# State-space layer, quantised context product and expert-weighted feed-forward

A Trainium2 kernel in Tile, and a series of changes to it. Each change is traced through the code, then its result is given.

The kernel steps through `order`, a software pipeline in which a Tile or State is projected at step s, convolved at s + 1, and a Tile's heads are computed at s + 2, or at s + 3 when it waits for its pair. The Tensor engine does the projections, transposes and head products into single-bank PSUM tiles. The Scalar engine evaluates activations and copies, the Vector engine runs the convolutions, decay scans and multiplies by `dt`, and GpSimd forms weight sums and the masks `mT`. Every buffer is a tagged pool tile with a fixed number of slots, and a slot passes to the next tile of its tag once all accessors of the present holder are done. After the loop, the rows are normalised, multiplied by the stored quantised matrices `kvq` and sent through the expert-weighted feed-forward part.

## The inputs

The reference program's inputs, by name, type and shape:

~~~text
x: float32 [2, 256, 512]
ctx_4096: float32 [2, 512, 512]
L0_attn_norm_w: float32 [512]
L0_attn_in_proj_w: float32 [18560, 512]
L0_attn_conv_w: float32 [10240, 4]
L0_attn_conv_b: float32 [10240]
L0_attn_dt_bias: float32 [128]
L0_attn_A_log: float32 [128]
L0_attn_Dp: float32 [128]
L0_attn_gnorm_w: float32 [8192]
L0_attn_out_proj_w: float32 [512, 8192]
L0_xattn_x1_scale: float32 [1]
L0_xattn_x1_zp: float32 [1]
L0_xattn_x2_scale: float32 [1]
L0_xattn_x2_zp: float32 [1]
L0_ffn_W: float32 [512, 512]
L0_ffn_b: float32 [512]
L0_ffn_A: float32 [512, 32]
L0_ffn_Bmat: float32 [32, 512]
L0_ffn_LiMEs: float32 [8, 32]
~~~

## The kernel

This version passes the check below. Parts that the changes do not touch are left out, as marked.

~~~python
from contextlib import ExitStack
import concourse.bass as bass
import concourse.tile as tile
from concourse import bass_isa, mybir
from concourse._compat import with_exitstack
F32 = mybir.dt.float32
AF = mybir.ActivationFunctionType
ALU = mybir.AluOpType
AX = mybir.AxisListType
PSUM = bass.MemoryType.PSUM
P = 128
NB = 2
NT = 4
T = NT * P
S = T // NB
D = 512
KD = D // P
NG = 8
GJ = 8
HD = 64
DI = NG * GJ * P
NE = 8
RANK = 32
NA = T // 2
NR = T + NB * P
WARMUP = 20
ROUND = 12582912.0
GATE0, HID0, B0, C0, DT0 = 0, 64, 128, 136, 144
def power(nc, pool, var, n, name):
    r0 = pool.tile([P, n], F32, tag="rs_r0", name=f"r0_{name}")
    ex = pool.tile([P, n], F32, tag="rs_ex", name=f"ex_{name}")
    nc.gpsimd.memset(ex[:], -0.5)
    nc.gpsimd.tensor_tensor(r0[:], var, ex[:], ALU.pow)
    return r0
def newton(engine, pool, out, r0, var, n, name):
    t0 = pool.tile([P, n], F32, tag="rs_t0", name=f"t0_{name}")
    engine.tensor_tensor(t0[:], r0[:], r0[:], ALU.mult)
    engine.tensor_tensor(t0[:], t0[:], var, ALU.mult)
    engine.tensor_scalar(t0[:], t0[:], -0.5, 1.5, ALU.mult, ALU.add)
    engine.tensor_tensor(out, r0[:], t0[:], ALU.mult)
# ... lines 41 to 66 left out
):
# ... lines 68 to 70 left out
    const = ctx.enter_context(tc.tile_pool(name="const", bufs=1))
    wpool = ctx.enter_context(tc.tile_pool(name="weights", bufs=4))
    small = ctx.enter_context(tc.tile_pool(name="small", bufs=2))
    acc = const.tile([P, NT, D], F32, name="acc")
    nc.scalar.preload_act_table_set("natural_log_exp_and_others")
    for t in range(NT):
        nc.sync.dma_start(out=acc[:, t, :], in_=x[t * P : (t + 1) * P, :])
    ones = const.tile([P, P], F32, name="ones")
    ident = const.tile([P, P], F32, name="ident")
    nw = const.tile([P, KD], F32, name="nw")
    nc.sync.dma_start(out=nw[:], in_=norm_w)
    dtb = const.tile([P, 1], F32, name="dtb")
    alog = const.tile([P, 1], F32, name="alog")
    cw = const.tile([P, 80, 4], F32, name="cw")
    cb = const.tile([P, 80], F32, name="cb")
    ncw = const.tile([P, NG, 4], F32, name="ncw")
    gw = const.tile([P, NG * GJ], F32, name="gw")
    dsk = const.tile([P, NG * GJ], F32, name="dsk")
    sc = const.tile([P, 4], F32, name="sc")
    rsc = const.tile([P, 4], F32, name="rsc")
    hT = const.tile([P, KD, T], F32, name="hT")
    dt = const.tile([P, NT, P], F32, name="dt")
    dram = ctx.enter_context(tc.tile_pool(name="scratch", bufs=1, space=bass.MemoryType.DRAM))
    decays = dram.tile([P, NR], F32, name="decays")
    kvq = dram.tile([NB * 2, P, 2, D], F32, name="kvq")
    main = ctx.enter_context(ExitStack())
    ps_y = main.enter_context(tc.tile_pool(name="ps_y", bufs=1, space=PSUM))
    ps_misc = main.enter_context(tc.tile_pool(name="ps_misc", bufs=1, space=PSUM))
    ps_seed = main.enter_context(tc.tile_pool(name="ps_seed", bufs=1, space=PSUM))
    ps_out = main.enter_context(tc.tile_pool(name="ps_out", bufs=1, space=PSUM))
    pool = main.enter_context(tc.tile_pool(name="main", bufs=2))
    proj = ctx.enter_context(ExitStack())
    ps_proj = proj.enter_context(tc.tile_pool(name="ps_proj", bufs=2, space=PSUM))
    seed = ps_seed.tile([P, T], F32, tag="seed", name="seed")
    nc.vector.memset(ones[:], 1.0)
    nc.vector.tensor_tensor_scan(ident[:], ones[:], ones[:], 0.0, ALU.mult, ALU.add)
    rowno = ps_misc.tile([P, P], F32, tag="misc", name="rowno")
    nc.tensor.matmul(rowno[:], ident[0:1, :], ones[0:1, :], start=True, stop=True)
    nc.vector.tensor_tensor(ident[:], rowno[:], ident[:], ALU.is_equal)
    warmup = ps_out.tile([P, P], F32, tag="po", name="warmup")
    for n in range(WARMUP):
        nc.tensor.matmul(warmup[:], ones[:], ones[:], start=True, stop=True)
    with ExitStack() as first:
        pro = first.enter_context(tc.tile_pool(name="pro", bufs=1))
        wdt = pool.tile([P, KD, P], F32, tag="conv", name="wdt")
# ... lines 116 to 118 left out
        mv = small.tile([P, NT, 2], F32, name="mv", bufs=1)
        for t in range(NT):
            st = pro.tile([P, 6], F32, tag="st", name=f"st_{t}", bufs=2)
            nc.vector.bn_stats(st[:], acc[:, t, :])
            nc.vector.bn_aggr(mv[:, t, :], st[:])
        both = pro.tile([P, NT], F32, name="both")
        nc.vector.tensor_scalar(both[:], mv[:, :, 1], 1.0 + 1e-5, 1e-10, ALU.mult, ALU.add)
        rboth = pro.tile([P, NT], F32, name="rboth")
        r0 = pro.tile([P, NT], F32, name="r0_both")
# ... lines 128 to 130 left out
        xh = [wpool.tile([P, 2, D], F32, tag="w", name=f"xh_{n}") for n in range(2)]
        pts = []
        for b in range(NB):
            for t in range(2):
                tt = 2 * b + t
                nc.vector.tensor_scalar(
                    xh[b][:, t, :], acc[:, tt, :], mv[:, tt, 0:1], rboth[:, tt : tt + 1], ALU.subtract, ALU.mult
                )
            if b == 0:
                halves = [
                    ps.tile([P, 2, S], F32, tag=tag, name=f"pt_0_{tag}")[:]
                    for ps, tag in ((ps_misc, "misc"), (ps_y, "py"))
                ]
            else:
                halves = [
                    ps_proj.tile([P, 2, S], F32, tag=tag, name=f"pt_1_{tag}")[:] for tag in "xy"
                ]
            pts.append(halves)
            for k in range(KD):
                for t in range(2):
                    nc.tensor.transpose(
                        halves[k // 2][:, k % 2, t * P : (t + 1) * P], xh[b][:, t, k * P : (k + 1) * P], ident[:]
                    )
        pdt = ps_out.tile([P, T], F32, tag="po", name="pdt")
        for b in range(NB):
            batch = slice(b * S, (b + 1) * S)
            nc.vector.tensor_tensor(
                hT[:, 0:2, batch], pts[b][0], nw[:, 0:2].unsqueeze(2).to_broadcast([P, 2, S]), ALU.mult
            )
            for k in range(2, KD):
                nc.scalar.mul(hT[:, k, batch], pts[b][1][:, k - 2, :], nw[:, k : k + 1])
            for k in range(KD):
                nc.tensor.matmul(pdt[:, batch], wdt[:, k, :], hT[:, k, batch], start=(k == 0), stop=(k == KD - 1))
        nega = pro.tile([P, 1], F32, name="nega")
        nc.scalar.activation(nega[:], alog[:], AF.Exp)
        nc.vector.tensor_scalar(nega[:], nega[:], -1.0, None, ALU.mult)
        soft0, soft1, soft2 = (
            wpool.tile([P, 4 * T], F32, tag="wo", name=f"soft_{n}", bufs=3) for n in range(3)
# ... lines 169 to 175 left out
        nc.scalar.activation(lg, u, AF.Ln)
        nc.vector.scalar_tensor_tensor(u, u, 1.0, e, ALU.subtract, ALU.subtract)
        nc.vector.tensor_tensor(v, v, u, ALU.subtract)
        nc.vector.tensor_tensor(dth, v, lg, ALU.add)
        nc.scalar.activation(within, dth, AF.Exp, scale=nega[:])
        zeros = pro.tile([P, P], F32, name="zeros")
# ... lines 182 to 194 left out
    def dt_by_tokens():
        ptd = ps_y.tile([P, NT, P], F32, tag="py", name="ptd")
        for t in range(NT):
            nc.tensor.transpose(ptd[:, t, :], dth[:, t * P : (t + 1) * P], ident[:])
        nc.vector.tensor_copy(dt[:], ptd[:])
    res = {}
    def residual(n):
        if n == 0:
            res["var"] = small.tile([P, NT], F32, name="vare", bufs=1)
            nc.vector.tensor_scalar(res["var"][:], mv[:, :, 1], 1e-5, None, ALU.add)
            res["r0"] = power(nc, small, res["var"][:], NT, "l0")
        elif n == 1:
            res["rstd"] = small.tile([P, NT], F32, name="rstd_l0", bufs=1)
            newton(nc.gpsimd, small, res["rstd"][:], res["r0"], res["var"][:], NT, "l0")
        else:
            t = n - 2
            x1 = pool.tile([P, D], F32, tag="conv", name=f"x1_{t}")
            nc.vector.tensor_scalar(
                x1[:], acc[:, t, :], mv[:, t, 0:1], res["rstd"][:, t : t + 1], ALU.subtract, ALU.mult
            )
            nc.gpsimd.tensor_tensor(acc[:, t, :], acc[:, t, :], x1[:], ALU.add)
    def quantise(n):
        b, m = divmod(n, 2)
        w = wpool.tile([P, 2, D], F32, tag="w", name=f"kvin_{n}")
# ... lines 219 to 224 left out
        nc.vector.tensor_scalar(w[:], w[:], 255.0, ROUND, ALU.min, ALU.add)
        nc.vector.tensor_scalar(w[:], w[:], ROUND, sc[:, 3:4], ALU.subtract, ALU.subtract)
        nc.sync.dma_start(out=kvq[n], in_=w[:])
        yield
# ... lines 229 to 232 left out
    hs = const.tile([P, 4, KD // 2, S], F32, name="hs")
    t1, t2, t3, t4 = (hs[:, n] for n in range(4))
    def sum_inputs():
        nc.gpsimd.tensor_tensor(t1, h00, h01, ALU.subtract)
        nc.gpsimd.tensor_tensor(t2, h11, t1, ALU.add)
        nc.gpsimd.tensor_tensor(t3, h11, h01, ALU.subtract)
        nc.gpsimd.tensor_tensor(t4, t2, h10, ALU.subtract)
    def project(pp, w):
        for k in range(KD):
            nc.tensor.matmul(pp, w[:, k, :], hT[:, k, :], start=(k == 0), stop=(k == KD - 1))
    def multiply(out, w, h, clear=False):
        for k in range(KD // 2):
            nc.tensor.matmul(out, w[:, k, :], h[:, k, :], start=clear and k == 0, stop=(k == KD // 2 - 1), skip_group_check=True)
    def by_batch(ap):
        return ap.rearrange("p (b s) -> p b s", b=NB)
    class Conv:
        def __init__(self, dst, pvs, w, c, name):
            self.dst, self.w = dst, w
            self.a = pool.tile([P, T], F32, tag="conv", name=f"conv_{name}")
            av, n = by_batch(self.a[:]), NB // len(pvs)
            self.parts = [(av[:, i * n : (i + 1) * n], pv) for i, pv in enumerate(pvs)]
            for a, pv in self.parts:
                nc.scalar.activation(a, pv, AF.Identity, bias=cb[:, c : c + 1], scale=w[:, 3:4])
        def finish(self):
            for d in range(1, 4):
                for a, pv in self.parts:
                    nc.vector.scalar_tensor_tensor(
                        a[:, :, d:], pv[:, :, : S - d], self.w[:, 3 - d : 4 - d], a[:, :, d:], ALU.mult, ALU.add
                    )
            nc.scalar.activation(self.dst, self.a[:], AF.Silu)
    class Tile:
        def __init__(self, c):
            self.c, self.name, self.plain = c, f"{c}", c <= GJ
            self.rows = HID0 + c, GATE0 + c
            self.lT, self.mT = [], []
    class State:
        def __init__(self, g):
            self.g, self.name, self.plain = g, f"bc_{g}", g <= 1
            self.rows = B0 + g, C0 + g
    def load(z):
        z.w = wpool.tile([P, 2, KD, P], F32, tag="w", name=f"w_{z.name}")
        for n, r in enumerate(z.rows):
            nc.sync.dma_start(out=z.w[:, n], in_=in_w[r])
        if isinstance(z, Tile):
            z.dec = load_decays(z.c)
    def sum_weights(z):
        if not z.plain:
            a11, a12, a21, a22 = (z.w[:, r, h, :] for r in range(2) for h in (lo, hi))
            s = pool.tile([P, 3, KD // 2, P], F32, tag="ws", name=f"ws_{z.name}")
            s1, s2, s4 = (s[:, n] for n in range(3))
            s3 = a21
            nc.gpsimd.tensor_tensor(s1, a21, a22, ALU.add)
            nc.gpsimd.tensor_tensor(s2, s1, a11, ALU.add)
            nc.gpsimd.tensor_tensor(s3, a21, a11, ALU.add)
            nc.gpsimd.tensor_tensor(s4, s2, a12, ALU.add)
            z.a11, z.a12, z.a22, z.s1, z.s2, z.s3, z.s4 = a11, a12, a22, s1, s2, s3, s4
    def begin(z):
        if isinstance(z, State) and z.plain:
            c = ps_out.tile([P, T], F32, tag="po", name=f"c_{z.g}")
            if z.g == 0:
                b = ps_misc.tile([P, T], F32, tag="misc", name="b_0")
            else:
                b = ps_proj.tile([P, T], F32, tag="x", name=f"b_{z.g}")
            z.xy = b[:], c[:]
        else:
            z.xy = [ps_proj.tile([P, T], F32, tag=n, name=f"{n}_{z.name}")[:] for n in "xy"]
        if z.plain:
            for n in range(2):
                project(z.xy[n], z.w[:, n])
            return
        z.h0, z.h1, z.g0, z.all = (z.xy[n][:, half] for n in range(2) for half in (slice(0, S), slice(S, T)))
        multiply(z.g0, z.s3, t3, clear=True)
        multiply(z.all, z.s2, t2)
        multiply(z.h0, z.a11, h00, clear=True)
        multiply(z.h1, z.s1, t1)
    def copy_first(z):
        if not z.plain:
            z.first = pool.tile([P, 2, S], F32, tag="first", name=f"first_{z.name}", bufs=1)
            nc.scalar.copy(z.first[:, 1], z.g0)
            nc.scalar.copy(z.first[:, 0], z.h0)
    def sum_begun(z):
        if not z.plain:
            z.g1 = pool.tile([P, S], F32, tag="g1", name=f"g1_{z.name}")[:]
            u = z.first[:, 0]
            nc.vector.tensor_tensor(u, z.all, u, ALU.subtract)
            nc.vector.tensor_tensor(z.h1, z.h1, u, ALU.subtract)
            nc.vector.tensor_tensor(z.g1, z.h1, z.first[:, 1], ALU.add)
            nc.vector.tensor_tensor(z.g0, z.g0, u, ALU.subtract)
    def complete(z):
        if not z.plain:
            multiply(z.h0, z.a12, h10)
            multiply(z.h1, z.s4, h11)
            multiply(z.g0, z.a22, t4)
    def start_conv(z):
        if isinstance(z, Tile):
            z.hid = pool.tile([P, T], F32, tag="hid", name=f"hid_{z.c}", bufs=3)
            z.convs = [Conv(z.hid[:], [by_batch(z.xy[0])], cw[:, z.c], z.c, f"h_{z.c}")]
            return
        g = z.g
        z.sT = [pool.tile([P, T], F32, tag=f"{n}T", name=f"{n}T_{g}", bufs=1) for n in "bc"]
        z.convs = [Conv(z.sT[0][:], [by_batch(z.xy[0])], cw[:, 64 + g], 64 + g, f"b_{g}")]
        if z.plain:
            pvs, w = [by_batch(z.xy[1])], cw[:, 72 + g]
        else:
            pvs, w = [a.unsqueeze(1) for a in (z.g0, z.g1)], ncw[:, g]
        z.convs.append(Conv(z.sT[1][:], pvs, w, 72 + g, f"c_{g}"))
    def gates(z, half):
        if half == 0:
            z.gate = pool.tile([P, T], F32, tag="gate", name=f"gate_{z.c}", bufs=3)
        cols = slice(half * S, (half + 1) * S)
        if not z.plain:
            nc.scalar.activation(z.gate[:, cols], (z.g0, z.g1)[half], AF.Silu, scale=-1.0)
        elif half == 0:
            nc.scalar.activation(z.gate[:], z.xy[1], AF.Silu)
    def inside(g, bT, cT):
        pcb = ps_misc.tile([P, NT, P], F32, tag="misc", name=f"pcb_{g}")
        for t in range(NT):
            tok = slice(t * P, (t + 1) * P)
            nc.tensor.matmul(pcb[:, t, :], bT[:, tok], cT[:, tok], start=True, stop=True)
        inner = pool.tile([P, NT + NB, P], F32, tag="inner", name=f"inner_{g}")
        nc.scalar.copy(inner[:, 0:NT, :], pcb[:])
        return inner
    def between(g, bT, cT, inner, bank):
        ps, tag = bank
        pcr = ps.tile([P, NB, P], F32, tag=tag, name=f"pcr_{g}")
        for b in range(NB):
            tok0 = slice(b * S, b * S + P)
            tok1 = slice(b * S + P, (b + 1) * S)
            nc.tensor.matmul(pcr[:, b, :], bT[:, tok0], cT[:, tok1], start=True, stop=True)
        nc.scalar.copy(inner[:, NT : NT + NB, :], pcr[:])
    def load_decays(c):
        decs = []
        for n in range(2):
            dec = pool.tile([P, NR], F32, tag="dec", name=f"dec_{c}_{n}", bufs=5)
            loads.append(
                nc.sync.dma_start(out=dec[:], in_=decays[2 * c + n].partition_broadcast(P))
            )
            decs.append(dec)
        return decs
    def by_tokens(z, bank):
        c = z.c
        ps, tag = ((ps_misc, "misc"), (ps_y, "py"))[bank]
        pht = ps.tile([P, NT, 2, HD], F32, tag=tag, name=f"pht_{c}")
        for t in range(NT):
            nc.tensor.transpose(
                pht[:, t].rearrange("p h d -> p (h d)"), z.hid[:, t * P : (t + 1) * P], ident[:]
            )
        z.pht = pht
    def times_dt(z):
        c, pht = z.c, z.pht
        z.hc = pool.tile([P, NT, 2, HD], F32, tag="hc", name=f"hc_{c}", bufs=2)
        nc.vector.tensor_tensor(
            z.hc[:],
            pht[:],
            dt[:, :, 2 * c : 2 * c + 2].unsqueeze(3).to_broadcast([P, NT, 2, HD]),
            ALU.mult,
        )
    def decayed(z, n):
        dec = z.dec[n]
        lT = pool.tile([P, NT + NB, P], F32, tag="lT", name=f"lT_{z.c}_{n}", bufs=3)
        nc.vector.tensor_tensor_scan(
            lT[:, 0:NT, :].rearrange("p t i -> p (t i)"), dec[:, 0:T], seed[:], 0.0, ALU.mult, ALU.add
        )
        for b in range(NB):
            nc.scalar.mul(lT[:, NT + b, :], dec[:, T + b * P : T + (b + 1) * P], lT[:, 2 * b, P - 1 : P])
        z.lT.append(lT)
    def weighted(z, n, inner):
        m = pool.tile([P, NT + NB, P], F32, tag="mT", name=f"mT_{z.c}_{n}", bufs=6)
        nc.gpsimd.tensor_tensor(m[:], z.lT[n][:], inner[:], ALU.mult)
        z.mT.append(m)
    def heads(z):
        ps, tag = ((ps_y, "py"), (ps_misc, "misc"))[z.c % 2]
        z.py = ps.tile([P, T], F32, tag=tag, name=f"py_{z.c}")
        for b in range(NB):
            t, x = 2 * b, NT + b
            for s, part in enumerate((slice(t, x + 1, x - t), slice(t + 1, t + 2))):
                for n in range(2):
                    nc.tensor.matmul(
                        z.py[n * HD : (n + 1) * HD, b * S + s * P : (b + 1) * S],
                        z.hc[:, 2 * b + s, n, :],
                        z.mT[n][:, part, :],
                        start=(s == 0),
                        stop=(s == 1),
                    )
    def gated(z, sqsum, yw):
        c, hid, gate, py = z.c, z.hid, z.gate, z.py
        y = pool.tile([P, T], F32, tag="y", name=f"y_{c}", bufs=1)
        nc.vector.scalar_tensor_tensor(
            py[:], hid[:], dsk[:, c : c + 1], py[:], ALU.mult, ALU.add
        )
        nc.vector.tensor_tensor(y[:], py[:], gate[:], ALU.mult)
        if c % GJ == 0:
            nc.scalar.activation(sqsum[:], y[:], AF.Square)
        else:
            sq = pool.tile([P, T], F32, tag="sq", name=f"sq_{c}", bufs=2)
            nc.scalar.activation(sq[:], y[:], AF.Square)
            nc.gpsimd.tensor_tensor(sqsum[:], sqsum[:], sq[:], ALU.add)
        nc.scalar.mul(yw, y[:], gw[:, c : c + 1])
    def norm(o):
        g = o.g
        pss = ps_y.tile([P, NT, P], F32, tag="py", name=f"pss_{g}")
        for t in range(NT):
            nc.tensor.transpose(pss[:, t, :], o.sqsum[:, t * P : (t + 1) * P], ident[:])
        var = small.tile([P, NT], F32, tag="var", name=f"var_{g}")
        nc.vector.tensor_reduce(var[:], pss[:], AX.X, ALU.add)
        nc.vector.tensor_scalar(var[:], var[:], 1.0 / (GJ * P), 1e-5, ALU.mult, ALU.add)
        o.rstd = small.tile([P, NT], F32, tag="rstd", name=f"rstd_{g}")
        newton(nc.gpsimd, small, o.rstd[:], power(nc, small, var[:], NT, f"g{g}"), var[:], NT, f"g{g}")
    class Out:
        def __init__(self, g):
            self.g, self.plain = g, g == NG - 1
            self.yw, self.wo, self.s1, self.t1, self.banks = [], [], [], [], []
    def new_yw(o):
        o.yw.append(pool.tile([P, 2, T], F32, tag="yw", name=f"yw_{o.g}_{len(o.yw)}", bufs=8))
    def left(o, r, h):
        return [w[:, h, r * S : (r + 1) * S] for w in o.yw]
    def right(o, h, n):
        cols = slice(n * (D // 2), (n + 1) * (D // 2))
        return [w[:, i, h, cols] for w in o.wo for i in range(2)]
    def load_wo(o):
        for m in range(2):
            w = wpool.tile([P, 2, 2, D], F32, tag="wo", name=f"wo_{o.g}_{m}", bufs=3)
            r0 = (o.g * GJ + 4 * m) * P
            nc.sync.dma_start(
                out=w[:], in_=out_w[r0 : r0 + 4 * P].rearrange("(i h p) o -> p i h o", p=P, h=2)
            )
            o.wo.append(w)
    def sum_s1s3(o, k):
        w = o.yw[k]
        s1 = pool.tile([P, S], F32, tag="s1", name=f"s1_{o.g}_{k}", bufs=5)
        nc.gpsimd.tensor_tensor(s1[:], w[:, 0, S:T], w[:, 1, S:T], ALU.add)
        nc.gpsimd.tensor_tensor(w[:, 0, S:T], w[:, 0, 0:S], w[:, 0, S:T], ALU.subtract)
        o.s1.append(s1[:])
    def sum_s2(o, k):
        w = o.yw[k]
        nc.gpsimd.tensor_tensor(w[:, 0, 0:S], o.s1[k], w[:, 0, 0:S], ALU.subtract)
    def sum_s4(o, k):
        w = o.yw[k]
        nc.gpsimd.tensor_tensor(w[:, 1, 0:S], w[:, 1, 0:S], w[:, 0, 0:S], ALU.subtract)
    def sum_t1(o, m):
        w = o.wo[m]
        t1 = pool.tile([P, 2, S], F32, tag="t1", name=f"t1_{o.g}_{m}")
        nc.gpsimd.tensor_tensor(t1[:], w[:, :, 0, S:D], w[:, :, 0, 0:S], ALU.subtract)
        o.t1.append(t1)
    def sum_t2(o, m):
        w = o.wo[m]
        nc.gpsimd.tensor_tensor(w[:, :, 0, 0:S], w[:, :, 1, S:D], o.t1[m][:], ALU.subtract)
    def sum_t3(o, m):
        w = o.wo[m]
        nc.gpsimd.tensor_tensor(w[:, :, 0, S:D], w[:, :, 1, S:D], w[:, :, 0, S:D], ALU.subtract)
    def sum_t4(o, m):
        w = o.wo[m]
        nc.gpsimd.tensor_tensor(w[:, :, 1, 0:S], w[:, :, 0, 0:S], w[:, :, 1, 0:S], ALU.subtract)
    usual_sums = {
        -4: [(sum_s1s3, 0)],
# ... lines 488 to 495 left out
    last_sums = {n + (n >= 4): of for n, of in usual_sums.items()}
    turns_of_sums = [usual_sums] * (NG - 2) + [last_sums]
    def block(o, lhs, rhs, name, split):
        o.po = ps_out.tile([P, 2, S], F32, tag="po", name=f"{name}_{o.g}")
        for t in range(2):
            if t == split:
                yield
            for k in range(GJ // 2):
                nc.tensor.matmul(
                    o.po[:, t, :], lhs[k][:, t * P : (t + 1) * P], rhs[k], start=(k == 0), stop=(k == GJ // 2 - 1)
                )
    def add_block(o, r, n):
        cols = slice(n * (D // 2), (n + 1) * (D // 2))
        for t in range(2):
            tt = 2 * r + t
            nc.vector.scalar_tensor_tensor(
                acc[:, tt, cols], o.po[:, t, :], o.rstd[:, tt : tt + 1], acc[:, tt, cols], ALU.mult, ALU.add
            )
    def seventh(o, m, split):
        sub, add = ALU.subtract, ALU.add
        early = o.g == NG - 2
        split = 1 if split else None
        if m == 0:
            yield from block(o, left(o, 0, 0), right(o, 0, 0), "m1", split)
            o.u = pool.tile([P, 2, S], F32, tag="ou", name=f"ou_{o.g}", bufs=1)
# ... lines 521 to 530 left out
        elif m == 3:
            yield from block(o, o.s1, [t[:, i] for t in o.t1 for i in range(2)], "m5", split)
            o.u4 = pool.tile([P, 2, S], F32, tag="ou4", name=f"ou4_{o.g}", bufs=1)
# ... lines 534 to 550 left out
    def project_out(o, t, tiles):
        for j in tiles:
            nc.tensor.matmul(
                o.banks[t],
                o.yw[j // 2][:, j % 2, t * P : (t + 1) * P],
                o.wo[j // 4][:, j // 2 % 2, j % 2, :],
                start=(j == 0),
                stop=(j == GJ - 1),
            )
    def add_out(o, t):
        nc.vector.scalar_tensor_tensor(
            acc[:, t, :], o.banks[t], o.rstd[:, t : t + 1], acc[:, t, :], ALU.mult, ALU.add
        )
    last = main.enter_context(tc.tile_pool(name="last", bufs=1))
    fa = last.tile([P, KD, RANK], F32, name="fa")
    lim = last.tile([NE, RANK], F32, name="lim")
    limT = last.tile([RANK, NE], F32, name="limT")
    fb8 = last.tile([P, NE], F32, name="fb8")
    s12 = last.tile([P, 1], F32, name="s12")
    mzp = last.tile([P, 1], F32, name="mzp")
    mhalf = last.tile([P, 1], F32, name="mhalf")
    warm = last.tile([P, 1], F32, name="warm")
# ... lines 573 to 586 left out
    def scales():
        nc.vector.tensor_scalar(ncw[:], cw[:, 72:80], -1.0, None, ALU.mult)
        nc.vector.reciprocal(rsc[:, 0:1], sc[:, 0:1])
        nc.vector.reciprocal(rsc[:, 2:3], sc[:, 2:3])
        nc.vector.tensor_tensor(s12[:], sc[:, 0:1], sc[:, 2:3], ALU.mult)
        nc.gpsimd.memset(mhalf[:], -0.5)
    def load_last():
        fbm = pool.tile([P, D], F32, tag="cT", name="fbm", bufs=1)
        ends["fbm"] = fbm
        nc.sync.dma_start(out=fbm[0:RANK, :], in_=ffn_bm)
        nc.sync.dma_start(out=fbm[RANK : RANK + 1, :], in_=ffn_b.rearrange("(o d) -> o d", o=1))
        for n in range(2 * NB):
            w = wpool.tile([P, 2, D], F32, tag="w", name=f"kv_{n}")
            nc.sync.dma_start(out=w[:], in_=kvq[n])
            kv.append(w)
        ends["wf"] = wpool.tile([P, KD, D], F32, tag="wo", name="wf", bufs=3)
        nc.sync.dma_start(out=ends["wf"][:], in_=ffn_w.rearrange("(k p) o -> p k o", p=P))
    class Rows:
        def __init__(self, t):
            self.t, self.acc = t, acc[:, t, :]
        def stats(self, name):
            t = self.t
            st = small.tile([P, 6], F32, tag="t_st", name=f"st_{name}_{t}")
            nc.vector.bn_stats(st[:], self.acc)
            self.mv = small.tile([P, 2], F32, tag="t_mv", name=f"mv_{name}_{t}", bufs=4)
            nc.vector.bn_aggr(self.mv[:], st[:])
            self.var = small.tile([P, 1], F32, tag="t_var", name=f"var_{name}_{t}", bufs=4)
            nc.vector.tensor_scalar(self.var[:], self.mv[:, 1:2], 1e-5, None, ALU.add)
            self.r0 = small.tile([P, 1], F32, tag="t_r0", name=f"r0_{name}_{t}", bufs=4)
            nc.gpsimd.tensor_tensor(self.r0[:], self.var[:], mhalf[:], ALU.pow)
        def scaled(self, name, scale):
            t = self.t
            t0 = small.tile([P, 1], F32, tag="t_t0", name=f"t0_{name}_{t}")
            nc.vector.scalar_tensor_tensor(t0[:], self.r0[:], self.r0[:], self.var[:], ALU.mult, ALU.mult)
            nc.vector.tensor_scalar(t0[:], t0[:], -0.5, 1.5, ALU.mult, ALU.add)
            r = small.tile([P, 1], F32, tag="t_r", name=f"r_{name}_{t}")
            if scale is None:
                nc.vector.tensor_tensor(r[:], self.r0[:], t0[:], ALU.mult)
            else:
                nc.vector.scalar_tensor_tensor(r[:], self.r0[:], t0[:], scale, ALU.mult, ALU.mult)
            self.x = pool.tile([P, D], F32, tag="hid", name=f"x_{name}_{t}", bufs=3)
            nc.vector.tensor_scalar(self.x[:], self.acc, self.mv[:, 0:1], r[:], ALU.subtract, ALU.mult)
        def quantise(self):
            x = self.x
            nc.scalar.activation(x[:], x[:], AF.Relu, bias=sc[:, 1:2])
            nc.vector.tensor_scalar(x[:], x[:], 255.0, ROUND, ALU.min, ALU.add)
            nc.vector.tensor_scalar(x[:], x[:], ROUND, sc[:, 1:2], ALU.subtract, ALU.subtract)
        def transpose(self, name, tag, bufs):
            ps, bank = ((ps_misc, "misc"), (ps_y, "py"))[self.t % 2]
            self.pt = ps.tile([P, KD, P], F32, tag=bank, name=f"pt_{name}_{self.t}")
            for k in range(KD):
                nc.tensor.transpose(self.pt[:, k, :], self.x[:, k * P : (k + 1) * P], ident[:])
            self.xT = pool.tile([P, KD, P], F32, tag=tag, name=f"xT_{name}_{self.t}", bufs=bufs)
            nc.scalar.copy(self.xT[:], self.pt[:])
        def product(self, bank, of, stop=True, ks=range(KD)):
            for k in ks:
                nc.tensor.matmul(bank, self.xT[:, k, :], of(k), start=(k == 0), stop=(stop and k == KD - 1))
    rows = [Rows(t) for t in range(NT)]
    def bank(name):
        return ends["ps"].tile([P, T], F32, tag="bank", name=name)[:]
    def context(t):
        rows[t].pq = bank(f"pq_{t}")
        rows[t].product(rows[t].pq, lambda k: kv[2 * (t // 2) + k // 2][:, k % 2, :])
    def add_context(t):
        nc.vector.scalar_tensor_tensor(acc[:, t, :], rows[t].pq, s12[:], acc[:, t, :], ALU.mult, ALU.add)
    sel = last.tile([P, 2, NB, NE], F32, name="sel")
    def odd(ap):
        return ap.rearrange("p (a two) -> p a two", two=2)[:, :, 1]
    def begin_select():
        ends["pa"] = ps_seed.tile([P, 2, NB, NE], F32, tag="seed", name="pa")
        ends["zT"] = pool.tile([P, T], F32, tag="sqsum", name="zT", bufs=1)
        ends["zp"] = pool.tile([P, T], F32, tag="bT", name="zp", bufs=1)
        nc.gpsimd.memset(ends["zp"][RANK : RANK + 1, :], 1.0)
    def select(t):
        xT, pa, zT, wf = rows[t].xT, ends["pa"], ends["zT"], ends["wf"]
        pz = ps_out.tile([RANK, P], F32, tag="po", name=f"pz_{t}")
# ... lines 663 to 672 left out
    def select_delta(t):
        b, half = divmod(t, 2)
        part = slice(half * HD, (half + 1) * HD)
        tok = slice(t * P, (t + 1) * P)
        nc.tensor.matmul(
            ends["pa"][part, 1, b, :], odd(ends["zT"][0:RANK, tok]), limT[:], start=True, stop=True
        )
    def feed_forward(t, ks=range(KD)):
        if ks[0] == 0:
            rows[t].pf = bank(f"pf_{t}")
        rows[t].product(rows[t].pf, lambda k: ends["wf"][:, k, :], stop=False, ks=ks)
    def weights_of_experts():
# ... lines 685 to 689 left out
        mx = last.tile([P, 2], F32, name="mx")
        nc.vector.tensor_reduce(mx[:], sel[:], AX.XY, ALU.max, apply_absolute_value=True)
        mall = last.tile([P, 2], F32, name="mall")
# ... lines 693 to 695 left out
        lo = last.tile([P, NB, NE], F32, name="lo")
        nc.vector.tensor_scalar(lo[:], sel[:, 0], mall[:, 0:1], None, ALU.mult)
        nc.vector.scalar_tensor_tensor(lo[:], sel[:, 1], mall[:, 1:2], lo[:], ALU.mult, ALU.add)
        def each(ap):
            return ap.unsqueeze(2).to_broadcast([P, NB, NE])
        red = last.tile([P, NB], F32, name="red")
        nc.vector.tensor_reduce(red[:], lo[:], AX.X, ALU.max)
        nc.vector.tensor_tensor(lo[:], lo[:], each(red[:]), ALU.subtract)
        nc.scalar.activation(lo[:], lo[:], AF.Exp, scale=0.5)
        nc.vector.tensor_reduce(red[:], lo[:], AX.X, ALU.add)
        nc.vector.reciprocal(red[:], red[:])
        nc.vector.tensor_tensor(lo[:], lo[:], each(red[:]), ALU.mult)
        top = last.tile([P, NB, NE], F32, name="top")
        for b in range(NB):
            nc.vector.max(top[:, b, :], lo[:, b, :])
        mk = last.tile([P, NB, NE], F32, name="mk")
        nc.vector.tensor_tensor(mk[:], lo[:], each(top[:, :, 1]), ALU.subtract)
        nc.scalar.activation(mk[:], mk[:], AF.Exp, scale=-2.0)
        nc.vector.tensor_scalar(mk[:], mk[:], 1.0, None, ALU.add)
# ... lines 715 to 721 left out
    def experts(lo):
        zT, zp, fbm = (ends[n] for n in ("zT", "zp", "fbm"))
        pwT = ps_misc.tile([NE, NA], F32, tag="misc", name="pwT")
        for b in range(NB):
            nc.tensor.matmul(pwT[:, b * P : (b + 1) * P], lo[:, b, :], ident[:], start=True, stop=True)
        feed_forward(3, range(1, 2))
        wT = last.tile([NE, NA], F32, name="wT")
        nc.vector.tensor_copy(wT[:], pwT[:])
        pmx = ps_y.tile([RANK, NA], F32, tag="py", name="pmx")
        nc.tensor.matmul(pmx[:], lim[:], wT[:], start=True, stop=True)
        feed_forward(3, range(2, KD))
        nc.vector.scalar_tensor_tensor(
            zp[0:RANK, :].rearrange("r (a two) -> r a two", two=2),
            zT[0:RANK, :].rearrange("r (a two) -> r a two", two=2),
            0.5,
            pmx[:].unsqueeze(2).to_broadcast([RANK, NA, 2]),
            ALU.mult,
            ALU.mult,
        )
        for t in range(NT):
            pf = rows[t].pf
            nc.tensor.matmul(pf, zp[0 : RANK + 1, t * P : (t + 1) * P], fbm[0 : RANK + 1, :], start=False, stop=True)
        for t in range(NT):
            pf = rows[t].pf
            out_t = pool.tile([P, D], F32, tag="lT", name=f"out_{t}", bufs=3)
            nc.vector.tensor_tensor(out_t[:], acc[:, t, :], pf, ALU.add)
            nc.sync.dma_start(out=out[t * P : (t + 1) * P, :], in_=out_t[:])
    outs = [Out(g) for g in range(NG)]
    ends_of = []
    def finish(pair):
        for z in pair:
            heads(z)
        for z in pair:
            g, j = divmod(z.c, GJ)
            o = outs[g]
            if j == 0:
                o.sqsum = pool.tile([P, T], F32, tag="sqsum", name=f"sqsum_{g}", bufs=1)
            if j % 2 == 0:
                new_yw(o)
            gated(z, o.sqsum, o.yw[-1][:, j % 2, :])
    GT = GJ + 1
    BC = GJ // 2
    order = []
    for g in range(NG):
        for q in range(GT):
            if q != BC:
                order.append((g, q, Tile(g * GJ + q - (q > BC))))
            elif g + 1 < NG:
                order.append((g, q, State(g + 1)))
    order += [(NG, q, None) for q in range(2)]
    usual = {1: (0, 0), 2: (1, 1), 4: (2, 0), 5: (3, 0), 6: (4, 0), 7: (5, 0), 8: (6, 1)}
    turns = [usual] * (NG - 2) + [{1: (0, 0), 2: (1, 0), 3: (3, 0), 5: (2, 0), 6: (4, 0), 7: (5, 0), 8: (6, 0)}]
    going = []
    inner = {}
    last_o = outs[NG - 1]
    def products_of_state(g, q):
        if g < NG and q == GT - 2:
            inner[g] = inside(g, *state.sT)
        if g < NG and q == GT - 1:
            between(g, *state.sT, inner[g], (ps_misc, "misc"))
    pair = []
    sum_inputs()
    load(order[0][2])
# ... lines 785 to 789 left out
    for s, (g, q, z) in enumerate(order):
        z1, z2 = (order[s - n][2] if s >= n else None for n in (1, 2))
        tile1 = isinstance(z1, Tile)
        c = g * GJ + q - (q > BC) if q != BC or g == NG else None
        if z:
            begin(z)
        if order[min(s + 1, len(order) - 1)][2]:
            load(order[s + 1][2])
            sum_weights(order[s + 1][2])
        while ends_of:
            ends_of.pop()()
        n, part = divmod(s - GJ, GT)
        if 0 <= n < 2 * NB and part <= 2:
            if part == 0:
                part_of_context = quantise(n)
            next(part_of_context)
        if z1:
            start_conv(z1)
        if isinstance(z2, Tile):
            times_dt(z2)
        if tile1:
            gates(z1, 0)
        if z:
            copy_first(z)
        if g > 0:
            products_of_state(g + 1, q)
        if tile1 and s > 1:
            decayed(z1, 0)
            weighted(z1, 0, inner[z1.c // GJ])
        if s == 1:
            state.convs[1].finish()
        if z1:
            if tile1:
                gates(z1, 1)
            z1.convs[0].finish()
        if z:
            sum_begun(z)
        if z1 and not tile1:
            z1.convs[1].finish()
            state = z1
        if q == 2 and 0 < g < NG:
            norm(outs[g - 1])
        for o, turn in ((outs[g] if g < NG else None, q - GT), (outs[g - 1], q)):
            if o and 0 <= o.g <= g and not o.plain:
                for stage, n in turns_of_sums[o.g].get(turn, ()):
                    stage(o, n)
        if tile1 and s > 1:
            decayed(z1, 1)
            weighted(z1, 1, inner[z1.c // GJ])
        if s == 1:
            inner[0] = inside(0, *state.sT)
            between(0, *state.sT, inner[0], (ps_y, "py"))
            nc.vector.tensor_copy(
                seed[:].rearrange("p (t i) -> p t i", t=NT), ident[:].unsqueeze(1).to_broadcast([P, NT, P])
            )
            for n in range(2):
                decayed(z1, n)
            for n in range(2):
                weighted(z1, n, inner[0])
        if g == 0:
            products_of_state(1, q)
        if g == NG and q == 0 or 0 < g < NG and q == 1:
            with tc.issue_after(loads[7].ins):
                load_wo(outs[g - 1])
        for n in (1, 2):
            turn = q + (n - 1) * GT
            if 0 <= g - n < NG - 1 and turn in turns[g - n]:
                going.append(seventh(outs[g - n], *turns[g - n][turn]))
        if going and next(going[0], True):
            going.pop()
        if g == NG and q == 0:
            proj.close()
            ends["ps"] = main.enter_context(tc.tile_pool(name="ps_tail", bufs=4, space=PSUM))
            last_o.banks.append(ps_out.tile([P, T], F32, tag="po", name="po_0")[:])
            project_out(last_o, 0, range(6))
        elif g == NG:
            last_o.banks += [bank(f"po_{t}") for t in range(1, NT)]
            project_out(last_o, 1, range(6))
            project_out(last_o, 2, range(2))
        if s == 0:
            begin(state)
            start_conv(state)
            state.convs[0].finish()
            dt_by_tokens()
        if isinstance(z2, Tile):
            pair.append(z2)
        done = len(pair) == 2 or len(pair) == 1 and (q < 2 or g == 0)
        free = 0
        if done:
            free = 1 - len(pair) % 2 * (1 - pair[0].c % 2)
            finish(pair)
            pair = []
        if z:
            complete(z)
        if tile1:
            by_tokens(z1, free)
        if 2 <= s < 2 + 2 + NT:
            residual(s - 2)
        if s == 1:
            scales()
        if isinstance(z, Tile) and z.c == NG * GJ - 1:
            load_last()
    project_out(last_o, 0, range(6, 7))
    project_out(last_o, 2, range(2, 6))
    norm(last_o)
    project_out(last_o, 0, range(7, GJ))
    add_out(last_o, 0)
# ... lines 897 to 910 left out
    for t in range(2):
        rows[t].transpose("l1", "hc", 2)
    for t in range(2, NT):
        rows[t].scaled("l1", rsc[:, 0:1])
# ... lines 915 to 925 left out
    for t in range(2, NT):
        rows[t].transpose("l1", "hc", 2)
    context(2)
    add_context(2)
    rows[2].stats("l2")
    rows[2].scaled("l2", None)
    for t in range(2):
        rows[t].transpose("l2", "dec", 5)
    context(3)
    nc.scalar.activation(warm[:], rows[1].mv[:, 1:2], AF.Exp, scale=-1.0)
# ... lines 936 to 943 left out
    for t in range(2, NT):
        rows[t].transpose("l2", "dec", 5)
    feed_forward(1, range(2))
    for t in range(2, NT):
# ... lines 948 to 955 left out
def kernel(**inputs):
# ... lines 957 to 991 left out
    for name, v in operands:
        v = np.ascontiguousarray(v)
        arrays[f"in_{name}"] = v
        args.append(
            nc.dram_tensor(f"in_{name}", v.shape, mybir.dt.from_np(v.dtype), kind="ExternalInput").ap()
        )
    args.append(nc.dram_tensor("out_0", (T, D), F32, kind="ExternalOutput").ap())
# ... lines 999 to 1003 left out
~~~

## The check

Each version is built for the chip and then run in the instruction-level simulator with its race detector on. The run must end, and the outputs must be finite and agree with the reference within bounds. A version can fail by a data race (a PSUM bank conflict among them), a semaphore race, a deadlock, NaN or inf, wrong values, a read of memory that it has not written, or a refusal by the build. The simulator fills memory that was never written with NaN and refuses most reads of bytes that still belong to an earlier tile. Tile gives a tile its slot at its first write; tiles of one tag take their slots in the order in which the code first writes them, while other ready work may be reordered; a deadlock over slots is found when the kernel is built.

## Change 1, to the kernel above

~~~diff
--- before.py
+++ after.py
@@ -76,6 +76,7 @@
     for t in range(NT):
         nc.sync.dma_start(out=acc[:, t, :], in_=x[t * P : (t + 1) * P, :])
     ones = const.tile([P, P], F32, name="ones")
+    ramp = const.tile([P, P], F32, name="ramp")
     ident = const.tile([P, P], F32, name="ident")
     nw = const.tile([P, KD], F32, name="nw")
     nc.sync.dma_start(out=nw[:], in_=norm_w)
@@ -103,10 +104,10 @@
     ps_proj = proj.enter_context(tc.tile_pool(name="ps_proj", bufs=2, space=PSUM))
     seed = ps_seed.tile([P, T], F32, tag="seed", name="seed")
     nc.vector.memset(ones[:], 1.0)
-    nc.vector.tensor_tensor_scan(ident[:], ones[:], ones[:], 0.0, ALU.mult, ALU.add)
+    nc.vector.tensor_tensor_scan(ramp[:], ones[:], ones[:], 0.0, ALU.mult, ALU.add)
     rowno = ps_misc.tile([P, P], F32, tag="misc", name="rowno")
-    nc.tensor.matmul(rowno[:], ident[0:1, :], ones[0:1, :], start=True, stop=True)
-    nc.vector.tensor_tensor(ident[:], rowno[:], ident[:], ALU.is_equal)
+    nc.tensor.matmul(rowno[:], ramp[0:1, :], ones[0:1, :], start=True, stop=True)
+    nc.vector.tensor_tensor(ident[:], rowno[:], ramp[:], ALU.is_equal)
     warmup = ps_out.tile([P, P], F32, tag="po", name="warmup")
     for n in range(WARMUP):
         nc.tensor.matmul(warmup[:], ones[:], ones[:], start=True, stop=True)
@@ -313,11 +314,11 @@
     def sum_begun(z):
         if not z.plain:
             z.g1 = pool.tile([P, S], F32, tag="g1", name=f"g1_{z.name}")[:]
-            u = z.first[:, 0]
-            nc.vector.tensor_tensor(u, z.all, u, ALU.subtract)
-            nc.vector.tensor_tensor(z.h1, z.h1, u, ALU.subtract)
+            u = pool.tile([P, S], F32, tag="u", name=f"u_{z.name}", bufs=1)
+            nc.vector.tensor_tensor(u[:], z.all, z.first[:, 0], ALU.subtract)
+            nc.vector.tensor_tensor(z.h1, z.h1, u[:], ALU.subtract)
             nc.vector.tensor_tensor(z.g1, z.h1, z.first[:, 1], ALU.add)
-            nc.vector.tensor_tensor(z.g0, z.g0, u, ALU.subtract)
+            nc.vector.tensor_tensor(z.g0, z.g0, u[:], ALU.subtract)
     def complete(z):
         if not z.plain:
             multiply(z.h0, z.a12, h10)
@@ -393,6 +394,9 @@
         nc.vector.tensor_tensor_scan(
             lT[:, 0:NT, :].rearrange("p t i -> p (t i)"), dec[:, 0:T], seed[:], 0.0, ALU.mult, ALU.add
         )
+        nc.vector.tensor_tensor_scan(
+            lT[:, 0:NT, :].rearrange("p t i -> p (t i)"), dec[:, 0:T], seed[:], 0.0, ALU.mult, ALU.add
+        )
         for b in range(NB):
             nc.scalar.mul(lT[:, NT + b, :], dec[:, T + b * P : T + (b + 1) * P], lT[:, 2 * b, P - 1 : P])
         z.lT.append(lT)
@@ -424,7 +428,7 @@
         if c % GJ == 0:
             nc.scalar.activation(sqsum[:], y[:], AF.Square)
         else:
-            sq = pool.tile([P, T], F32, tag="sq", name=f"sq_{c}", bufs=2)
+            sq = pool.tile([P, T], F32, tag="sq", name=f"sq_{c}", bufs=1)
             nc.scalar.activation(sq[:], y[:], AF.Square)
             nc.gpsimd.tensor_tensor(sqsum[:], sqsum[:], sq[:], ALU.add)
         nc.scalar.mul(yw, y[:], gw[:, c : c + 1])
@@ -805,12 +809,12 @@
             next(part_of_context)
         if z1:
             start_conv(z1)
-        if isinstance(z2, Tile):
-            times_dt(z2)
         if tile1:
             gates(z1, 0)
         if z:
             copy_first(z)
+        if isinstance(z2, Tile):
+            times_dt(z2)
         if g > 0:
             products_of_state(g + 1, q)
         if tile1 and s > 1:
@@ -822,13 +826,13 @@
             if tile1:
                 gates(z1, 1)
             z1.convs[0].finish()
+        if q == 2 and 0 < g < NG:
+            norm(outs[g - 1])
         if z:
             sum_begun(z)
         if z1 and not tile1:
             z1.convs[1].finish()
             state = z1
-        if q == 2 and 0 < g < NG:
-            norm(outs[g - 1])
         for o, turn in ((outs[g] if g < NG else None, q - GT), (outs[g - 1], q)):
             if o and 0 <= o.g <= g and not o.plain:
                 for stage, n in turns_of_sums[o.g].get(turn, ()):
@@ -873,16 +877,14 @@
             dt_by_tokens()
         if isinstance(z2, Tile):
             pair.append(z2)
-        done = len(pair) == 2 or len(pair) == 1 and (q < 2 or g == 0)
-        free = 0
+        done = len(pair) == 2 or len(pair) == 1 and q < 2 and g > 0
         if done:
-            free = 1 - len(pair) % 2 * (1 - pair[0].c % 2)
             finish(pair)
             pair = []
         if z:
             complete(z)
         if tile1:
-            by_tokens(z1, free)
+            by_tokens(z1, int(done))
         if 2 <= s < 2 + 2 + NT:
             residual(s - 2)
         if s == 1:
~~~

The change adds tiles `ramp` and `u`, repeats the scan in `decayed`, cuts `sq` to one buffer, moves `times_dt` and `norm`, and alters the `done` rule and the `by_tokens` bank. Two things are to be checked: whether every `misc` and `py` tile can get its slot in the new order, and whether `hid`, `gate`, `hc` and `mT` have enough buffers for pairs in group 0.

`misc` and `py` have one buffer each. With `int(done)`, `by_tokens` writes `pht` to `py` after `finish(pair)`, whose `gated` calls have already read `py`; otherwise it writes to `misc`. In the next step `times_dt(z2)`, now after `copy_first(z)`, still precedes the other takers: `pcb` and `pcr` in `products_of_state`, `pss` in `norm`, then `heads` and the next `by_tokens`. `nc.scalar.copy` ends `pcb` and `pcr` in the call that fills them, and `tensor_reduce` ends `pss`. In both tags every last reader stands before the next first write.

In group 0, tile 0 now waits for tile 1. At s = 3, before `finish(pair)`, `hid` and `gate` are live for tiles 0, 1 and 2, three against `bufs=3`. `mT` has two per tile, six against `bufs=6`, and `hc` has two against `bufs=2`. Tiles 4, 5 and 6 give these counts at s = 8; at s = 5 `z1` is a State, so tiles 2 and 3 have no third beside them. Per partition, `ramp` and `u` add 512 + 1024 bytes against 2048 given up by `sq`.

Verdict: it passes the check.

Result: the version passed the check.

## Change 2, on top of change 1

~~~diff
--- before.py
+++ after.py
@@ -378,9 +378,6 @@
             nc.tensor.transpose(
                 pht[:, t].rearrange("p h d -> p (h d)"), z.hid[:, t * P : (t + 1) * P], ident[:]
             )
-        z.pht = pht
-    def times_dt(z):
-        c, pht = z.c, z.pht
         z.hc = pool.tile([P, NT, 2, HD], F32, tag="hc", name=f"hc_{c}", bufs=2)
         nc.vector.tensor_tensor(
             z.hc[:],
@@ -813,8 +810,6 @@
             gates(z1, 0)
         if z:
             copy_first(z)
-        if isinstance(z2, Tile):
-            times_dt(z2)
         if g > 0:
             products_of_state(g + 1, q)
         if tile1 and s > 1:
~~~

The change folds `times_dt` into `by_tokens`, so that `hc` is written directly after the transposes, one step earlier than before. Two things are to be checked: whether two `hc` buffers suffice when each tile's `hc` must last from `by_tokens` until `heads` of its pair, and whether `dt` is written before the first `by_tokens` multiplies by it.

In each step `finish(pair)` comes before `by_tokens(z1, int(done))`, and the last readers of `hc` are the matmuls in `heads`. When `done` is true, the pair's `hc` tiles have had their last reader placed before the new one is written, leaving one live. When `done` is false, `pair` holds at most one tile, so its `hc` and the new one make two, against `bufs=2`. For tiles 0, 1 and 2: `hc` of 0 is written at s = 1, of 1 at s = 2; `heads` reads both at s = 3, and then tile 2 writes.

`dt_by_tokens()` is called at s == 0 and ends with `nc.vector.tensor_copy(dt[:], ptd[:])`. The first `by_tokens` has `z1` equal to tile 0, at s = 1, so its multiply follows that copy in the code, and Tile tracks the read of `dt` after the write. The multiply also reads `pht` straight after its transposes, so `misc` or `py` is released without waiting for anything in the next step.

Verdict: it passes the check.

Result: the version passed the check.

## Change 3, on top of change 1

~~~diff
--- before.py
+++ after.py
@@ -391,9 +391,6 @@
     def decayed(z, n):
         dec = z.dec[n]
         lT = pool.tile([P, NT + NB, P], F32, tag="lT", name=f"lT_{z.c}_{n}", bufs=3)
-        nc.vector.tensor_tensor_scan(
-            lT[:, 0:NT, :].rearrange("p t i -> p (t i)"), dec[:, 0:T], seed[:], 0.0, ALU.mult, ALU.add
-        )
         nc.vector.tensor_tensor_scan(
             lT[:, 0:NT, :].rearrange("p t i -> p (t i)"), dec[:, 0:T], seed[:], 0.0, ALU.mult, ALU.add
         )
@@ -813,13 +810,13 @@
             gates(z1, 0)
         if z:
             copy_first(z)
-        if isinstance(z2, Tile):
-            times_dt(z2)
         if g > 0:
             products_of_state(g + 1, q)
         if tile1 and s > 1:
             decayed(z1, 0)
             weighted(z1, 0, inner[z1.c // GJ])
+        if isinstance(z2, Tile):
+            times_dt(z2)
         if s == 1:
             state.convs[1].finish()
         if z1:
~~~

The change removes one of the two identical scans in `decayed` and moves `times_dt(z2)` from before `products_of_state` to after `weighted`. Two things are to be checked: whether the one remaining scan writes all of `lT` that `nc.scalar.mul` and `weighted` read from it, and whether `pcb` and `pcr` can get the `misc` slot while `pht` still awaits its read in `times_dt`.

The remaining `tensor_tensor_scan` writes `lT[:, 0:NT, :]`, four blocks of 128 columns, from `dec[:, 0:T]`, `seed` and 0.0. `lT` is not among its inputs, so the removed line produced the same 512 values. `nc.scalar.mul` reads the last column of blocks 0 and 2 and writes blocks 4 and 5. `weighted` thus reads six written blocks.

At g = 1, q = 7, `misc` (`bufs=1`) holds the `pht` of the q = 5 tile, since at q = 6 `pair` was empty and `int(done)` was 0. The matmuls into `pcb` wait for that slot, and `nc.scalar.copy` waits for them. The reader of `pht` is `nc.vector.tensor_tensor`. From `products_of_state` to that read, the Vector engine has only the scan, which needs `dec`, `seed` and an `lT` slot, not `pcb`. `heads` at q = 5 freed both `hc` slots. The multiply proceeds, `pht` is released and `pcb` follows. At q = 8 only a scan stands between `pcr` and the Vector read of the next `pht`, and the second `hc` slot is free.

Verdict: it passes the check.

Result: the version passed the check.

## Change 4, on top of change 1

~~~diff
--- before.py
+++ after.py
@@ -382,12 +382,10 @@
     def times_dt(z):
         c, pht = z.c, z.pht
         z.hc = pool.tile([P, NT, 2, HD], F32, tag="hc", name=f"hc_{c}", bufs=2)
-        nc.vector.tensor_tensor(
-            z.hc[:],
-            pht[:],
-            dt[:, :, 2 * c : 2 * c + 2].unsqueeze(3).to_broadcast([P, NT, 2, HD]),
-            ALU.mult,
-        )
+        for t in range(NT):
+            for n in range(2):
+                h = 2 * c + n
+                nc.scalar.mul(z.hc[:, t, n], pht[:, t, n], dt[:, t, h : h + 1])
     def decayed(z, n):
         dec = z.dec[n]
         lT = pool.tile([P, NT + NB, P], F32, tag="lT", name=f"lT_{z.c}_{n}", bufs=3)
@@ -813,13 +811,13 @@
             gates(z1, 0)
         if z:
             copy_first(z)
-        if isinstance(z2, Tile):
-            times_dt(z2)
         if g > 0:
             products_of_state(g + 1, q)
         if tile1 and s > 1:
             decayed(z1, 0)
             weighted(z1, 0, inner[z1.c // GJ])
+        if isinstance(z2, Tile):
+            times_dt(z2)
         if s == 1:
             state.convs[1].finish()
         if z1:
~~~

The change replaces the multiply in `times_dt` with eight `nc.scalar.mul` calls and moves the `times_dt(z2)` call from before `products_of_state` to after `weighted`. Two things are to be checked: whether `pcb` and `pcr` can get the `misc` slot while `pht` still awaits its read in `times_dt`, and whether each block of `z.hc` is scaled by its own column of `dt`.

Take g = 1. At q = 5 `finish(pair)` has emptied `pair`; at q = 6 `z2` is the State, so `done` is false and `by_tokens(z1, int(done))` puts the `pht` of the q = 5 tile in `misc`, `bufs=1`. At q = 7 `products_of_state` calls `inside`, whose matmuls need that slot for `pcb`. The only readers of `pht` are the eight `nc.scalar.mul`, now after `weighted`.

Ahead of them on the Scalar engine stands `nc.scalar.copy(inner[:, 0:NT, :], pcb[:])`, and the kernel's `tc.manual_schedule` makes the Scalar engine issue its instructions in the order written. The copy waits for the matmuls into `pcb`; the matmuls wait for the single `misc` slot; the slot waits for the multiplies, since a release depends on all accessors; the multiplies wait behind the copy. Nothing in the circle can start. Group 0 escapes, because there `products_of_state(1, q)` comes after `times_dt(z2)`.

The scaling itself is right: block `z.hc[:, t, n]` takes column `h = 2 * c + n` of `dt` for the same t, eight blocks of 64 columns. The slot alone decides.

Verdict: it deadlocks.

Result: the version deadlocked.

~~~text
DeadlockException: Deadlock detected!
Tile wo_1_1_1953 (needed by I-1954, InstDMACopy from kernel.py::458) is waiting for a slot of tag 'wo' of pool 'weights' (bufs=3); all of that tag's slots are held by wo_0_0_1019, wo_0_1_1021, wo_1_0_1951.
Tile dec_15_1_1580 (needed by I-1581, InstDMACopy from kernel.py::369) is waiting for a slot of tag 'dec' of pool 'main' (bufs=5); all of that tag's slots are held by dec_13_0_1382, dec_13_1_1384, dec_14_0_1497, dec_14_1_1499, dec_15_0_1578.
Tile w_17_1791 (needed by I-1792, InstDMACopy from kernel.py::276) is waiting for a slot of tag 'w' of pool 'weights' (bufs=4); all of that tag's slots are held by kvin_1_1684, w_14_1494, w_15_1575, w_16_1672.
[cut]
~~~
